# Adjacency thresholding by Sign with a unit scale, and activation-table warm-ups on the scalar queue of the fast path

A Trainium2 kernel in raw Bass, reviewed for correctness before it was run.

## The reference

~~~python
import numpy as np
import jax
import jax.numpy as jnp
def _softmax(x, axis=-1):
    return jax.nn.softmax(x, axis=axis)
def _gelu(x):
    return jax.nn.gelu(x, approximate=True)
def _silu(x):
    return jax.nn.silu(x)
def _sigmoid(x):
    return jax.nn.sigmoid(x)
def _layernorm(x, axis=-1, eps=1e-05):
    m = jnp.mean(x, axis=axis, keepdims=True)
    v = jnp.var(x, axis=axis, keepdims=True)
    return (x - m) / jnp.sqrt(v + eps)
def _scatter_add(tgt, idx, src, axis=0):
    return tgt.at[idx].add(src)
def _segment_sum(src, seg, n):
    return jax.ops.segment_sum(src, seg, n)
kernel_name = 'mk_adj_preln_d2_adj_r2_26a72e'
def setup_inputs(seed: int=0):
    np.random.seed(seed)
    _w = jnp.asarray
    def _rec_inputs():
        import jax
        import jax.numpy as jnp
        _gk = jax.random.key(seed)
        x = -0.000929 + 1 * jax.random.normal(jax.random.fold_in(_gk, 1), (8192, 128), jnp.float32)
        _a = jax.random.bernoulli(jax.random.fold_in(_gk, 2), 0.00195312, (8192, 8192))
        _a = jnp.logical_or(_a, jnp.swapaxes(_a, -1, -2))
        _a = jnp.logical_or(_a, jnp.eye(8192, dtype=bool))
        adj = _a.astype(jnp.int32)
        return (x, adj)
    x, adj = _rec_inputs()
    def _L0_gnn_setup():
        import jax, jax.numpy as jnp
        import numpy as np
        N = 4096
        IN = 128
        OUT = 128
        THR = 0.0001
        ALPHA = 0.2
        NEG = -1000000000.0
        key = jax.random.key(seed)
        k1, k2, k3, k4 = jax.random.split(key, 4)
        inp = jax.random.normal(k1, (N, IN), jnp.float32)
        W = jax.random.normal(k2, (IN, OUT), jnp.float32) * (1.414 * np.sqrt(2.0 / (IN + OUT)))
        a = jax.random.normal(k3, (2 * OUT, 1), jnp.float32) * (1.414 * np.sqrt(2.0 / (2 * OUT + 1)))
        adj = jax.random.randint(k4, (N, N), 0, 2, jnp.int32)
        return {'input': inp, 'W': W, 'a': a, 'adj': adj, 'M': N}
    _L0_gnn_all = _L0_gnn_setup()
    _L0_gnn_in = {k: v for k, v in _L0_gnn_all.items() if k in ('W', 'a')}
    del _L0_gnn_all
    def _L1_gnn_setup():
        import jax, jax.numpy as jnp
        import numpy as np
        ALPHA = 0.2
        NEG_INF = -9000000000000000.0
        key = jax.random.key(seed)
        k1, k2, k3, k4 = jax.random.split(key, 4)
        N, F_IN, F_OUT = (4096, 128, 128)
        h = jax.random.normal(k1, (N, F_IN), dtype=jnp.float32)
        adj = jax.random.randint(k2, (N, N), 0, 2, dtype=jnp.int32)
        W = jax.random.normal(k3, (F_IN, F_OUT), dtype=jnp.float32) * (1.414 / np.sqrt(F_IN))
        a = jax.random.normal(k4, (2 * F_OUT, 1), dtype=jnp.float32) * (1.414 / np.sqrt(2 * F_OUT))
        return {'h': h, 'adj': adj, 'W': W, 'a': a}
    _L1_gnn_all = _L1_gnn_setup()
    _L1_gnn_in = {k: v for k, v in _L1_gnn_all.items() if k in ('W', 'a')}
    del _L1_gnn_all
    return {'x': x, 'adj': adj, 'L0_gnn_W': _L0_gnn_in['W'], 'L0_gnn_a': _L0_gnn_in['a'], 'L1_gnn_W': _L1_gnn_in['W'], 'L1_gnn_a': _L1_gnn_in['a']}
def reference(x, adj, L0_gnn_W, L0_gnn_a, L1_gnn_W, L1_gnn_a):
    import jax
    import jax.numpy as jnp
    def _L0_gnn_ref(input, W, a, adj, M):
        import jax, jax.numpy as jnp
        import numpy as np
        N = 4096
        IN = 128
        OUT = 128
        THR = 0.0001
        ALPHA = 0.2
        NEG = -1000000000.0
        h = input @ W
        a_src = a[:OUT, 0]
        a_dst = a[OUT:, 0]
        e = jax.nn.leaky_relu((h[:M] @ a_src)[:, None] + (h @ a_dst)[None, :], negative_slope=ALPHA)
        valid = (adj[:M] > 0) & (h.sum(axis=1) != 0)[None, :]
        att = jax.nn.softmax(jnp.where(valid, e, NEG), axis=1)
        att = jnp.where(valid, att, 0.0)
        L = valid.sum(axis=1).astype(h.dtype)
        top = att.max(axis=1)
        attention = jnp.where(att >= THR, att, 0.0) * L[:, None]
        attention = jnp.where((top > THR)[:, None], attention, 0.0)
        h_prime = attention @ h
        return jax.nn.elu(h[:M] + h_prime)
    def _L1_gnn_ref(h, adj, W, a):
        import jax, jax.numpy as jnp
        import numpy as np
        ALPHA = 0.2
        NEG_INF = -9000000000000000.0
        Wh = h @ W
        F_out = W.shape[1]
        e_src = Wh @ a[:F_out, 0]
        e_dst = Wh @ a[F_out:, 0]
        e = jax.nn.leaky_relu(e_src[:, None] + e_dst[None, :], negative_slope=ALPHA)
        attention = jax.nn.softmax(jnp.where(adj > 0, e, NEG_INF), axis=1)
        h_prime = attention @ Wh
        return h_prime
    h = jnp.maximum(_layernorm(x, axis=-1), 0.0)
    x = x + _L0_gnn_ref(h, L0_gnn_W, L0_gnn_a, adj, 8192)
    h = jnp.maximum(_layernorm(x, axis=-1), 0.0)
    x = x + _L1_gnn_ref(h, adj, L1_gnn_W, L1_gnn_a)
    return x
_drawn_inputs = setup_inputs
def setup_inputs(seed=0):
    import zlib
    import numpy as np
    out = dict(_drawn_inputs(seed))
    spreads = {}
    factors = {'L1_gnn_a': 8.0}
    for name, (base, spread) in spreads.items():
        noise = np.random.default_rng([zlib.crc32(name.encode()), seed]).standard_normal(out[name].shape)
        drawn = base * np.exp(spread * noise) if base else spread * noise
        out[name] = jnp.asarray(drawn.astype(out[name].dtype))
    for name, factor in factors.items():
        out[name] = (out[name] * factor).astype(out[name].dtype)
    return out
~~~

## The kernel before

This version passed the check below.

Parts that the change does not touch are left out, as marked.

~~~python
from contextlib import ExitStack
import concourse.bass as bass
from concourse import mybir
ALU = mybir.AluOpType
ACT = mybir.ActivationFunctionType
AX = mybir.AxisListType
F32 = mybir.dt.float32
BF16 = mybir.dt.bfloat16
U8 = mybir.dt.uint8
U16 = mybir.dt.uint16
I32 = mybir.dt.int32
N = 8192
F = 128
P = 128
T = N // P
FZ = F + 1
HZ = F + 3
ALPHA = 0.2
THR = 1e-4
EPS = 1e-5
CH = 2048
NC = N // CH
SLOTS = 2
BP = P // 4
ADJS = 3
ACCS = 3
UJ = 8
U = T // UJ
UC = U // NC
Q = 16
QT = T // Q
QN = QT * P
XP = 8
XQ = 4
UN = 6
LEAD = 4
LOOPS = (T - LEAD) // UN
G = 8
GW = G * P
NG = T // G
BK = 4
HALVES = 2
COLS = 2
LC = N // BK // COLS
CT = T // COLS
SBT = 8
SUBS = CT // SBT
NSUB = T // SBT
PIECES = HALVES * BK * BK
ORDER = [3, 0, 1, 2, 4, 5, 6, 7]
KEPT = COLS * ORDER[0]
PASSES = list(range(NG * COLS)) + [KEPT + 1] + [COLS * g + c for g in ORDER[1:] for c in range(COLS)]
NA = 6
ER = 5
RING = 4
FOLDS = 8
CB = CH // P
STEEP = 200.0
FAST_SPREAD = 85.0
SHIFT = 30.0
MARGIN = 0.01
SMALL = 1e-30
NEVER = 1e30
def kernel_program(nc, x, adj, W0, a0, W1, a1, out):
    ctx = ExitStack()
    def sb(name, shape, dt=F32):
        return ctx.enter_context(nc.sbuf_tensor(name, shape, dt))
    def ps(name, cols):
        return ctx.enter_context(nc.psum_tensor(name, [P, cols], F32))
    sems = {}
    def sem(name):
        if name not in sems:
            sems[name] = ctx.enter_context(nc.semaphore(name))
        return sems[name]
    with ctx:
        arena = sb("arena", [P, 5 * N])
        def part(start, size):
            return arena[:, start:start + size]
        d_row = part(0, N)
# ... lines 80 to 84 left out
        h_all = sb("h_all", [P, T, HZ])
        half_step = sb("half_step", [P, 1])
        piece_rows = sb("piece_rows", [P, T * BK * COLS], I32)
        ident = sb("ident", [P, P])
        ones = sb("ones", [P, P])
        one_each = sb("one_each", [P, BP])
        a_three = sb("a_three", [P, 3])
        a_threes = [a_three, sb("a_three1", [P, 3])]
        W_exts = [sb(f"W_ext{i}", [P, F + 4]) for i in range(2)]
        WT = sb("WT", [P, P])[:]
# ... lines 95 to 97 left out
                                              ("mean", "var", "std", "rstd", "tmp", "invalid")]
        extremes = sb("extremes", [P, 3])[:]
        extreme = sb("extreme", [P, 1])
        extreme_diag = sb("extreme_diag", [P, 3])
        z_sums = sb("z_sums", [P, XP])
        z_sum_all = sb("z_sum_all", [P, 1])[:]
        verdict = sb("verdict", [P, 1])
        sd_next = sb("sd_next", [P, T, 3])
        rows_of = sb("rows_of", [P, BK, P])
        cnt = [sb(f"cnt{i}", [P, BK, G, COLS]) for i in range(2)]
        quarter_counts = sb("quarter_counts", [P, BK, G])
        inv = sb("inv", [P, G])
        fl = sb("fl", [P, G])
        mean_row = sb("mean_row", [P, F])
        sd_col = sb("sd_col", [P, T, 3])
        D_col = sb("D_col", [P, T])
        rho_col = sb("rho_col", [P, T])
        r_col = sb("r_col", [P, T])
        low_exp = sb("low_exp", [P, 2])
        at_risk = sb("at_risk", [P, T])
        path = sb("path", [P, 1], I32)
        lin = sb("lin", [P, T])
        top = sb("top", [P, 1])
        low = sb("low", [P, 1])
        base = sb("base", [P, 1])
        exp_bias = sb("exp_bias", [P, 3])
        flag = sb("flag", [P, 3])
        z_part = sb("z_part", [P, SLOTS, NC])
        cnt_part = sb("cnt_part", [P, SLOTS, NC])
        v_part = sb("v_part", [P, NC])
        v_top = sb("v_top", [P, 4])
        neg_m = sb("neg_m", [P, SLOTS])
        z_sum = sb("z_sum", [P, UN])
        n_edges = sb("n_edges", [P, UN])
        theta = sb("theta", [P, UN])
        scale = sb("scale", [P, UN])
        empty = sb("empty", [P, UN])
        x_res = rows_of[:, 0:ACCS, :]
        h_res = st[:].rearrange("p t k -> p (t k)").rearrange("p (b f) -> p b f", f=F)
        y = rows_of[:, ACCS, :]
        y_exp = WT
        rest = r_rows[:]
        x_out = piece_rows[:, 0:ACCS * F].bitcast(F32).rearrange("p (b f) -> p b f", f=F)
# ... lines 141 to 146 left out
        x_mid = nc.dram_tensor("x_mid", [N, F], F32, kind="Internal").ap()
        h_mid = nc.dram_tensor("h_mid", [N, F], F32, kind="Internal").ap()
        r_mid = nc.dram_tensor("r_mid", [1, N], F32, kind="Internal").ap()
        h1_mid = nc.dram_tensor("h1_mid", [NG - 1, P, GW], F32, kind="Internal").ap()
        d_mid = nc.dram_tensor("d_mid", [1, N], F32, kind="Internal").ap()
        edgesT = nc.dram_tensor("edgesT", [SUBS, P, SBT * GW], U8, kind="Internal").ap()
        packs = [part(h * CT * P, CT * P) for h in range(HALVES)]
        pack_bytes = [w.bitcast(U8).rearrange("p (a w k) -> p k a w", a=BK, k=BK) for w in packs]
        pack_words = [w.rearrange("p (a m j) -> p m a j", a=BK, j=BP) for w in packs]
        edges = part(2 * N, ER * SBT * GW // 4)
        edge_words = edges.rearrange("p (s b h i) -> p s h b i", s=ER, b=SBT, h=HALVES)
        edge_bytes = edges.bitcast(U8).rearrange("p (s b n k) -> p s b k n", s=ER, b=SBT, k=BK)
        edge_blocks = edges.bitcast(U8).rearrange("p (s w) -> p s w", s=ER)
        adj_in = [part(4 * N - (NA - i) * LC, LC).bitcast(I32) for i in range(NA)]
        assert 2 * N + ER * SBT * GW // 4 <= 4 * N - NA * LC
        adj_in_loaded = [sem(f"adj_in_loaded{i}") for i in range(NA)]
        masked = sem("masked")
        turned = sem("edges_turned")
# ... lines 165 to 233 left out
        TP = T // XP
# ... lines 235 to 256 left out
        def acc_tile(g, k):
            b = bank(g % 2 * (G // 2) + k // 2)
            return b[:, k % 2 * 256:k % 2 * 256 + FZ]
        def sums_of(g):
            four = bank(g % 2 * (G // 2), G // 2).rearrange("p (k c) -> p k c", c=256)
            return four[:, :, F]
# ... lines 263 to 266 left out
            r = r_ps if g == 0 else r_row[:, row * GW:(row + 1) * GW]
            return r.rearrange("p (k n) -> p k n", k=BK)
        def piece(n):
            g, c = divmod(PASSES[n // PIECES], COLS)
            r = n % PIECES
            h, k, a = r // (BK * BK), r // BK % BK, r % BK
            return g, c, h, k, a
        def load_piece(pool, n):
            g, c, h, k, a = piece(n)
            if n >= NA:
                pool.wait_ge(masked, n - NA + 1)
            column = ((g * G + 2 * k + h) * BK + a) * COLS + c
            pool.indirect_dma_start(adj_in[n % NA], None, adj_pieces,
                                    bass.IndirectOffsetOnAxis(ap=piece_rows[:, column:column + 1], axis=0))\
                .then_inc(adj_in_loaded[n % NA], 16)
        def mask_piece(act, n):
            g, c, h, k, a = piece(n)
            act.wait_ge(adj_in_loaded[n % NA], 16 * (n // NA + 1))
            if n >= PIECES and k == 0 and a == 0:
                act.wait_ge(turned, turn_number(n // PIECES - 1, h, SUBS - 1))
            into = cnt[g % 2][:, a, 2 * k + h, c:c + 1] if n < NG * COLS * PIECES else None
            nc.scalar.activation(pack_bytes[h][:, k, a], adj_in[n % NA], ACT.Sign, bias=half_step[:, 0:1], scale=STEEP,
                                 accum_out=into).then_inc(masked, 1)
        def turn_number(turn, h, s):
            return turn * HALVES * SUBS + h * SUBS + s + 1
        def place(turn, s):
            return (turn if turn < NG * COLS else turn + 1) * SUBS + s
        def slot(place):
            return place % ER
        def turn_edges(dve, turn, h, s):
            at = place(turn, s)
            if s == 0:
                dve.wait_ge(masked, turn * PIECES + (h + 1) * BK * BK)
            if at // SUBS in (KEPT + 1, KEPT + 2):
                dve.wait_ge(edges_stored, 16 * SUBS)
            nc.vector.transpose(edge_words[:, slot(at), h],
                                pack_words[h][:, s * SBT:(s + 1) * SBT])\
                .then_inc(turned, 1)
        def pool_fast(pool):
            steps = [0]
            def step(ins):
                steps[0] += 1
                ins.then_inc(index_made, 1)
# ... lines 310 to 391 left out
            sp.wait_ge(h1_stored, 16 * (NG - 1))
            sp.wait_ge(hr_ready, NG)
            sp.wait_ge(summed, NG * T)
            for i in range(NG - 1):
                sp.dma_start(h_all[:, part_of(1, i), 0:F], h1_mid[i].rearrange("p (t f) -> p t f", f=F))\
                    .then_inc(h1_loaded, 16)
            store_x(NG - 1)
            store_r(1)
            load_r(2, slice(0, N))
            sp.wait_ge(x_stored, 16 * NG)
            sp.wait_ge(z_turned[1], NG)
            for g in range(NG):
                load_residual(g)
                if g >= 1:
                    store_out(g - 1)
            store_out(NG - 1)
            sp.wait_ge(out_stored, 16 * BK * NG)
        def scalar_fast(act):
            def deviation(layer, no, c):
                act.wait_ge(var_ready[layer], no + 1)
                nc.scalar.activation(std[:, c], var[:, c], ACT.Sqrt).then_inc(std_ready[layer], 1)
            def keep_first_zT(i):
                act.wait_ge(z_turned[0], i + 1)
                if i >= 2:
                    act.wait_ge(h_done[0], 2 * (i - 1))
                nc.scalar.activation(zTs[i % 2], zT_ps(0, i), ACT.Relu).then_inc(zT_ready[0], 1)
            def keep_zT(i):
                act.wait_ge(z_turned[1], i + 1)
                nc.scalar.activation(yy, zT_ps(1, i), ACT.Relu, accum_out=z_sums[:, i:i + 1])\
                    .then_inc(zT_ready[1], 1)
            def keep_h(i):
                if i < NG - 1:
                    act.wait_ge(x_stored, 16 * (i + 1))
                for half in range(2):
                    act.wait_ge(h_done[1], 2 * i + half + 1)
                    ps = h_ps(1, i, half)
                    nc.scalar.activation(sd_next[:, half_of(i, half), :], ps[:, :, F:F + 3], ACT.Identity)\
                        .then_inc(sd_kept, 1)
                    into = tiles(ye)[:, half * TP // 2:(half + 1) * TP // 2, :] if i < NG - 1 \
                        else h_all[:, half_of(i, half), 0:F]
                    nc.scalar.activation(into, ps[:, :, 0:F], ACT.Identity).then_inc(h_kept[1], 1)
            def elu(g):
                act.wait_ge(acc_read, g + 1)
                if g >= 1:
                    act.wait_ge(h1_stored, 16 * g)
                nc.scalar.activation(ye, yy, ACT.Relu, scale=-1.0).then_inc(y_neg_ready, 1)
                act.wait_ge(y_neg_ready, g + 1)
                nc.scalar.activation(ye, ye, ACT.Exp, scale=-1.0).then_inc(y_exp_ready, 1)
            def make_hr(g):
                act.wait_ge(h_folded, g + 1)
                if g >= 1:
                    act.wait_ge(acc_read, g)
                for t in range(G):
                    b = g * G + t
                    last = nc.scalar.activation(tiles(hr)[:, t, :], h_all[:, b, 0:F], ACT.Identity,
                                                scale=D_inv[:, b:b + 1])
                last.then_inc(hr_ready, 1)
            def exps(layer):
                d = sds[layer][:, :, 1]
                act.wait_ge(lin_ready, layer + 1)
                nc.scalar.activation(r_col[:], lin[:], ACT.Exp, scale=ALPHA - 1.0).then_inc(r_ready, 1)
                nc.scalar.activation(D_col[:], d, ACT.Exp, scale=ALPHA, bias=exp_bias[:, 0:1])
                nc.scalar.activation(rho_col[:], d, ACT.Exp, scale=1.0 - ALPHA, bias=exp_bias[:, 1:2])\
                    .then_inc(exps_ready, 1)
                if layer == 0:
                    nc.scalar.activation(D_inv[:], d, ACT.Exp, scale=-ALPHA, bias=exp_bias[:, 2:3])
                    nc.scalar.activation(low_exp[:, 0:1], low[:], ACT.Exp, scale=ALPHA, bias=exp_bias[:, 0:1])
                    nc.scalar.activation(low_exp[:, 1:2], low[:], ACT.Exp, scale=1.0 - ALPHA, bias=exp_bias[:, 1:2])
            zT_at = {3: 0, 4: 1, 7: 2, 8: 3}
            for i in range(XP):
                load_x(act, i, 1)
            act.wait_ge(set_up, 1)
            deviation(0, 0, slice(0, T // 2))
            for i in range(PIECES):
                if i == 6:
                    deviation(0, 1, slice(T // 2, T))
                if i in zT_at:
                    keep_first_zT(zT_at[i])
                if i == PIECES - 2:
                    exps(0)
                mask_piece(act, i)
            for s in range(1, NG * COLS + 1):
                for i in range(PIECES):
                    if s % COLS == 0 and i == 8:
                        make_hr(s // COLS - 1)
                    if s % COLS == 0 and s >= 4 and i == 18:
                        deviation(1, s // COLS - 2, part_of(1, s // COLS - 2))
                    if s % COLS == 0 and s >= 4 and i == 29:
                        keep_zT(s // COLS - 2)
                    mask_piece(act, s * PIECES + i)
                    if s % COLS == 0 and s >= 4 and i == PIECES - 1:
                        keep_h(s // COLS - 2)
                    if s % COLS == 1 and s >= 3 and i == BK * BK:
                        elu((s - 3) // COLS)
            elu(NG - 1)
            deviation(1, NG - 1, part_of(1, NG - 1))
            keep_zT(NG - 1)
            keep_h(NG - 1)
            exps(1)
            for n in range((NG * COLS + 1) * PIECES, len(PASSES) * PIECES):
                mask_piece(act, n)
        def tensor_fast(pe):
            def join_counts(g):
                pe.wait_ge(quartered, g + 1)
                for a in range(BK):
                    last = nc.tensor.matmul(counts_at(g), rows_of[:, a, :], quarter_counts[:, a, :],
                                            start=False, stop=(a == BK - 1), skip_group_check=True)
                last.then_inc(counted, 1)
            def turn_W(layer):
                pe.wait_ge(w_loaded[layer], 48)
                if layer == 1:
                    pe.wait_ge(WT_ready, 1)
                nc.tensor.transpose(bank(6)[:, 0:P], W_exts[layer][:, 0:F], ident[:]).then_inc(W_turned, 1)
            def join_Wa(layer):
                pe.wait_ge(WT_ready, layer + 1)
                if layer == 1:
                    pe.wait_ge(W_ext_ready, 1)
                nc.tensor.matmul(bank(7)[:, 0:3], WT, a_threes[layer][:], start=True, stop=True).then_inc(Wa_done, 1)
# ... lines 510 to 528 left out
            def spread(layer):
                pe.wait_ge(extremes_ready, layer + 1)
                nc.tensor.transpose(spread_ps[0:3, 0:P], extremes, ident[:]).then_inc(extremes_turned, 1)
                pe.wait_ge(extreme_ready, layer + 1)
                nc.tensor.matmul(spread_ps[:, P:P + 3], ones[0:3, :], extreme_diag[0:3, :], start=True, stop=True)\
                    .then_inc(extreme_spread, 1)
                pe.wait_ge(diag_ready, layer + 1)
                for i in range(2):
                    c = slice(i * 512, (i + 1) * 512)
                    last = nc.tensor.matmul(r_ps[:, c], ones[:], r_diag[:, c], start=True, stop=True)
                last.then_inc(r_spread, 1)
                nc.tensor.transpose(rT_ps[0:T, 0:P], r_col[:], ident[:]).then_inc(r_turned, 1)
            def sum_tiles(layer, g):
                for j in range(T):
# ... lines 543 to 560 left out
                    elif g == 0 and j == 8:
# ... lines 562 to 564 left out
                        pe.wait_ge(risk_ready, 1)
                        nc.tensor.matmul(risk_ps[:, 0:1], ones[:], flag[:, 0:1], start=True, stop=True)\
                            .then_inc(risk_spread, 1)
            pe.wait_ge(ident_made, 2)
# ... lines 569 to 587 left out
        def vector_fast(dve):
# ... lines 589 to 629 left out
            def keep_zT(i):
                dve.wait_ge(z_turned[0], i + 1)
                if i >= 2:
                    dve.wait_ge(h_done[0], 2 * (i - 1))
                nc.vector.tensor_scalar(zTs[i % 2], zT_ps(0, i), 0.0, None, ALU.max).then_inc(zT_ready[0], 1)
            def keep_h(i):
                for half in range(2):
                    dve.wait_ge(h_done[0], 2 * i + half + 1)
                    nc.vector.tensor_copy(h_all[:, half_of(i, half), :], h_ps(0, i, half)).then_inc(h_kept[0], 1)
            def extreme_values(layer):
# ... lines 640 to 644 left out
                else:
                    dve.wait_ge(sd_kept, 2 * NG)
                nc.vector.tensor_reduce(extremes[:, 0:1], d, AX.X, ALU.max)
                if layer == 0:
                    nc.vector.tensor_scalar(invalid[:], sd[:, :, 2], 0.0, None, ALU.is_equal)
# ... lines 650 to 652 left out
                nc.vector.tensor_scalar(extremes[:, 1:2], extremes[:, 1:2], -1.0, None, ALU.mult)
                nc.vector.tensor_reduce(extremes[:, 2:3], invalid[:], AX.X, ALU.max).then_inc(extremes_ready, 1)
                dve.wait_ge(extremes_turned, layer + 1)
                link(nc.vector.tensor_reduce(extreme[0:3, :], spread_ps[0:3, 0:P], AX.X, ALU.max))
                nc.vector.tensor_scalar(extreme_diag[0:3, :], ident[0:3, 0:3], extreme[0:3, 0:1], None, ALU.mult)\
                    .then_inc(extreme_ready, 1)
# ... lines 659 to 664 left out
                if layer == 0:
                    nc.vector.tensor_scalar(exp_bias[:, 2:3], top[:], ALPHA, -SHIFT, ALU.mult, ALU.add)
                nc.vector.tensor_scalar(lin[:], sd[:, :, 0], top[:, 0:1], 0.0, ALU.add, ALU.max)\
                    .then_inc(lin_ready, 1)
            def diagonals(layer):
# ... lines 670 to 680 left out
            def judge(layer):
                link(nc.vector.tensor_tensor(flag[:, 2:3], top[:], low[:], ALU.subtract))
                link(nc.vector.tensor_scalar(flag[:, 2:3], flag[:, 2:3], FAST_SPREAD, None, ALU.is_gt))
                if layer == 0:
                    link(nc.vector.tensor_tensor(verdict[:], flag[:, 2:3], flag[:, 1:2], ALU.max))
                else:
                    link(nc.vector.tensor_tensor(flag[:, 2:3], flag[:, 2:3], flag[:, 1:2], ALU.max))
                    link(nc.vector.tensor_tensor(verdict[:], verdict[:], flag[:, 2:3], ALU.max))
                    dve.wait_ge(risk_spread, 1)
                    link(nc.vector.tensor_scalar(flag[:, 1:2], risk_ps[:, 0:1], 0.0, None, ALU.is_gt))
                    link(nc.vector.tensor_tensor(verdict[:], verdict[:], flag[:, 1:2], ALU.max))
                    nc.vector.tensor_copy(path[:], verdict[:])
            def fold(layer, i):
                D = D_col[:].rearrange("p (t o) -> p t o", o=1)
                if i == 0:
                    nc.vector.tensor_copy(h_all[:, :, F:FZ], D)
                c = slice(i * T // FOLDS, (i + 1) * T // FOLDS)
                nc.vector.tensor_tensor(h_all[:, c, 0:F], h_all[:, c, 0:F], D[:, c].to_broadcast([P, T // FOLDS, F]),
                                        ALU.mult).then_inc(h_folded, 1)
            def scales(g):
                mine = slice(g * G, (g + 1) * G)
                nc.vector.tensor_scalar(fl[:], r_col[:, mine], low_exp[:, 1:2], low_exp[:, 0:1], ALU.max, ALU.mult)
                dve.wait_ge(summed, (g + 1) * T)
                link(nc.vector.tensor_scalar(inv[:], sums_of(g), SMALL, 2.0, ALU.max, ALU.mult))
                nc.vector.scalar_tensor_tensor(at_risk[:, mine], sums_of(g), THR * 1.001, fl[:], ALU.mult, ALU.is_gt)
                link(nc.vector.reciprocal(inv[:], inv[:]))
                dve.wait_ge(counted, g + 1)
                link(nc.vector.scalar_tensor_tensor(inv[:], counts_at(g), float(N), inv[:], ALU.add, ALU.mult))
                dve.wait_ge(hr_ready, g + 1)
                if g >= 1:
                    dve.wait_ge(h_done[1], 2 * g)
            def scaled(g, k):
                cols = slice(k * F, (k + 1) * F)
                return nc.vector.scalar_tensor_tensor(yy[:, cols], acc_tile(g, k)[:, 0:F], inv[:, k:k + 1],
                                                      hr[:, cols], ALU.mult, ALU.add)
            def finish_0(g, step):
                if step == 0:
                    scales(g)
                elif step == 1:
                    for k in range(G // 2):
                        scaled(g, k)
                elif step == 2:
                    for k in range(G // 2, G):
                        last = scaled(g, k)
                    last.then_inc(acc_read, 1)
                elif step == 3:
                    dve.wait_ge(y_exp_ready, g + 1)
                    link(nc.vector.scalar_tensor_tensor(ye, ye, -1.0, yy, ALU.add, ALU.max))
                elif step == 4:
                    dve.wait_ge(xr_loaded, 16 * BK * (g + 1))
# ... lines 731 to 741 left out
            def finish_1(g):
                dve.wait_ge(summed, (NG + g + 1) * T)
                nc.vector.tensor_scalar(fl[:], sums_of(g), 0.0, None, ALU.is_le)
                link(nc.vector.tensor_scalar(inv[:], sums_of(g), SMALL, None, ALU.max))
                link(nc.vector.reciprocal(inv[:], inv[:]))
                dve.wait_ge(res_loaded, (g + 1) * 16)
                for k in range(G):
# ... lines 749 to 754 left out
                for k in range(G):
                    cols = slice(k * F, (k + 1) * F)
                    last = nc.vector.scalar_tensor_tensor(xo[:, cols], acc_tile(g, k)[:, 0:F], inv[:, k:k + 1],
                                                          xr[:, cols], ALU.mult, ALU.add)
                last.then_inc(acc_read, 1)
            def form_tiles(layer, g, between):
                for j in range(T):
# ... lines 762 to 768 left out
                    if m >= RING:
                        dve.wait_ge(summed, m - RING + 1)
                    nc.vector.scalar_tensor_tensor(wTs[m % RING].rearrange("p (k n) -> p k n", k=BK), r_of(layer, g),
                                                   rho_col[:, j:j + 1], edge_bytes[:, slot(m // SBT), j % SBT],
                                                   ALU.max, ALU.mult).then_inc(formed, 1)
                    between(j)
            def fold_next(layer, g, j):
                if g == 0 and j % (T // FOLDS) == 0 and j < T - T // FOLDS:
                    fold(layer, j // (T // FOLDS) + 1)
            def turn_next(layer, g, j):
                chunk = (layer * NG + g) * COLS + j // CT + 1
                turn = chunk if layer == 0 else chunk - 1
                if j % CT in turn_at and chunk != NG * COLS and turn < len(PASSES):
                    h, s = turn_at[j % CT]
                    at = place(turn, s)
                    if at >= ER:
                        dve.wait_ge(formed, (at - ER + 1) * SBT)
                    turn_edges(dve, turn, h, s)
            turn_at = {15: (0, 0), 17: (0, 1), 19: (0, 2), 24: (0, 3), 25: (1, 0), 27: (1, 1), 29: (1, 2), 31: (1, 3)}
            turn_late = {1: (1, 1), 3: (1, 2), 5: (1, 3)}
            finish_at = {5: 0, 7: 1, 9: 2, 34: 3, 36: 4, 37: 5, 44: 6, 45: 7, 46: 8}
            nc.vector.memset(half_step[:], -STEEP / 2)
            nc.vector.memset(a_threes[0][:, 2:3], 1.0)
            nc.vector.memset(a_threes[1][:, 2:3], 1.0)
            nc.vector.memset(ones[:], 1.0).then_inc(set_up, 1)
            link(nc.vector.memset(rows_of[:], 0.0))
            dve.wait_ge(ident_made, 2)
            link(nc.vector.tensor_reduce(one_each[:], ident[:].rearrange("p (b i) -> p i b", b=BK), AX.X, ALU.add))
            for a in range(BK):
                nc.vector.tensor_copy(rows_of[:, a, a * BP:(a + 1) * BP], one_each[:])
            keep_WT(0)
            for i in range(XP // 2):
                last = first_statistics(i)
            link(last)
            variance(0, slice(0, T // 2))
            first_statistics(4)
            inverse(0, 0, slice(0, T // 2))
            normalise(0, 0, x_part(0), x_part(0))
            normalise(0, 1, x_part(1), x_part(1))
            keep_WT(1)
            first_statistics(5)
            first_statistics(6)
            link(first_statistics(7))
# ... lines 812 to 866 left out
            for g in range(NG):
                if g == 1:
                    dve.wait_ge(r_loaded[2], 16)
                def between(j):
# ... lines 871 to 873 left out
                    if g == 0 and j == 2:
                        nc.vector.tensor_reduce(flag[:, 0:1], at_risk[:], AX.X, ALU.max).then_inc(risk_ready, 1)
                        link(nc.vector.tensor_reduce(z_sum_all, z_sums[:], AX.X, ALU.add))
                        nc.vector.tensor_scalar(mean_cols, ones[:], z_sum_all, 1.0 / N, ALU.mult, ALU.mult)\
                            .then_inc(mean_ready, 1)
                    if g == 0 and j == 12:
# ... lines 880 to 904 left out
        def general_prepare(layer, x_in, W_in, a_in):
# ... lines 906 to 917 left out
            WT = part(at, P)
# ... lines 919 to 963 left out
            TQ = T // XQ
# ... lines 965 to 981 left out
            def vector_rows(dve):
# ... lines 983 to 1027 left out
                d = sd_col[:, :, 1]
                nc.vector.tensor_reduce(extremes[:, 0:1], d, AX.X, ALU.max)
                if first:
                    nc.vector.tensor_scalar(invalid, sd_col[:, :, 2], 0.0, None, ALU.is_equal)
# ... lines 1032 to 1034 left out
                nc.vector.tensor_scalar(extremes[:, 1:2], extremes[:, 1:2], -1.0, None, ALU.mult)
                nc.vector.tensor_reduce(extremes[:, 2:3], invalid, AX.X, ALU.max).then_inc(extremes_ready, 1)
                nc.vector.scalar_tensor_tensor(d_valid, invalid, -NEVER, d, ALU.mult, ALU.add)\
                    .then_inc(d_valid_ready, 1)
                wait(dve, extremes_turned, 1, 1)
                link(nc.vector.tensor_reduce(extreme[0:3, :], ps_a[0:3, 0:P], AX.X, ALU.max))
                nc.vector.tensor_scalar(extreme_diag[0:3, :], ident[0:3, 0:3], extreme[0:3, 0:1], None, ALU.mult)\
                    .then_inc(extreme_ready, 1)
# ... lines 1043 to 1048 left out
                if not first:
                    wait(dve, hnT_ready, Q, Q)
                    link(nc.vector.tensor_reduce(hn_sum, hn_sums, AX.X, ALU.add))
                    nc.vector.tensor_scalar(mean_cols, ones[:], hn_sum, 1.0 / N, ALU.mult, ALU.mult)\
                        .then_inc(mean_ready, 1)
                    dve.wait_ge(mean_done, 1)
                    nc.vector.tensor_copy(mean_row[:], hn_ps[0][:, 0:F])
            def scalar_rows(act):
                def deviation(i):
                    c = slice(i * TQ, (i + 1) * TQ)
                    wait(act, var_ready, XQ, i + 1)
                    nc.scalar.activation(std[:, c], var[:, c], ACT.Sqrt).then_inc(std_ready, 1)
                def keep(q):
                    tiles = slice(q * QT, (q + 1) * QT)
# ... lines 1063 to 1077 left out
            def tensor_rows(pe):
# ... lines 1079 to 1105 left out
                wait(pe, extreme_ready, 1, 1)
                nc.tensor.matmul(ps_b[:, 0:3], ones[0:3, :], extreme_diag[0:3, :], start=True, stop=True)\
                    .then_inc(extreme_spread, 1)
                wait(pe, d_valid_ready, 1, 1)
# ... lines 1110 to 1117 left out
        def general_path(layer, x_in, x_to):
# ... lines 1119 to 1122 left out
            LK = 2 * NC
# ... lines 1124 to 1145 left out
            SHIFT_LINKS = 4
            TILE_LINKS = SHIFT_LINKS + (3 if first else 1)
            FINISH_LINKS = 3
            RES = 32 if first else 16
# ... lines 1150 to 1201 left out
            def scalar_rows(act):
# ... lines 1203 to 1208 left out
                def step(it, st):
                    for c in range(NC):
                        for u in range(c * UC, (c + 1) * UC):
                            move_unit(it, st, u)
                        if first and c == 1 and runs(st, 2):
                            wait(act, acc_read, it, 1, st - 1)
                            wait(act, rest_link, it, 2, (st - 3) * 2 + 1)
                            nc.scalar.activation(y_exp[:], y[:], ACT.Relu, scale=-1.0).then_inc(y_neg_ready, 1)
                            wait(act, y_neg_ready, it, 1, st - 1)
                            nc.scalar.activation(y_exp[:], y_exp[:], ACT.Exp, scale=-1.0).then_inc(y_exp_ready, 1)
                    if runs(st, 0):
                        wait(act, m_ready, it, 1, st + 1)
                        for c in range(NC):
                            w = weights[st % SLOTS][:, chunk(c)]
                            wait(act, lrelu_done, it, NC, st * NC + c + 1)
                            nc.scalar.activation(w, w, ACT.Exp, bias=neg_m[:, st % SLOTS:st % SLOTS + 1])\
                                .then_inc(e_ready, 1)
                steps(act, step)
# ... lines 1227 to 1259 left out
            def vector_rows(dve):
# ... lines 1261 to 1267 left out
                def probe(it, st, c):
# ... lines 1269 to 1273 left out
                    wait(dve, adj_used, it, LK, st * LK + c + 1)
                    nc.vector.tensor_reduce(v_part[:, c:c + 1], w, AX.X, ALU.max).then_inc(probe_link, 1)
                    wait(dve, probe_link, it, NC, st * NC + c + 1)
                    nc.vector.tensor_scalar(w, w, 0.0, None, ALU.is_gt, ALU.add,
                                            accum_out=cnt_part[:, st % SLOTS, c:c + 1]).then_inc(probed, 1)
                def shift(it, st):
                    wait(dve, probed, it, NC, (st + 1) * NC)
                    tlink(nc.vector.tensor_reduce(v_top[:, 0:1], v_part[:], AX.X, ALU.max), it, st, 1)
                    tlink(nc.vector.tensor_scalar(v_top[:, 1:2], v_top[:, 0:1], base[:, 0:1], None, ALU.add),
                          it, st, 2)
                    tlink(nc.vector.tensor_tensor(v_top[:, 2:3], v_top[:, 1:2],
                                                  sd_col[:, bass.ds(it * UN + st, 1), 0], ALU.add), it, st, 3)
                    tlink(nc.vector.scalar_tensor_tensor(v_top[:, 3:4], v_top[:, 2:3], ALPHA, v_top[:, 2:3],
                                                         ALU.mult, ALU.max), it, st, 4)
                    nc.vector.tensor_scalar(neg_m[:, st % SLOTS:st % SLOTS + 1], v_top[:, 3:4], -1.0, -MARGIN,
                                            ALU.mult, ALU.add).then_inc(m_ready, 1)
                def lrelu(it, st, c):
# ... lines 1291 to 1293 left out
                    wait(dve, lrelu_link, it, NC, st * NC + c + 1)
                    nc.vector.scalar_tensor_tensor(w, w, ALPHA, w, ALU.mult, ALU.max).then_inc(lrelu_done, 1)
                def mask(it, st, c):
                    w = weights[st % SLOTS][:, chunk(c)]
                    wait_adj(dve, it, st, NC + c)
                    wait(dve, e_ready, it, NC, st * NC + c + 1)
                    nc.vector.scalar_tensor_tensor(w, adj_buf[(st * LK + NC + c) % ADJS], 0.0, w, ALU.max, ALU.min,
                                                   accum_out=z_part[:, st % SLOTS, c:c + 1]).then_inc(adj_used, 1)
                def row_sums(it, st):
# ... lines 1303 to 1318 left out
                def finish(it, st):
# ... lines 1320 to 1323 left out
                    wait(dve, summed, it, U, (g + 1) * U)
                    flink(nc.vector.tensor_scalar(scale[:, b], z, SMALL, None, ALU.max), it, st, 1)
                    flink(nc.vector.reciprocal(scale[:, b], scale[:, b]), it, st, 2)
                    no = g // ACCS
                    dve.wait_ge(res_loaded[g % ACCS], it * (UN // ACCS * RES) + (no + 1) * RES)
                    if first:
                        flink(nc.vector.tensor_tensor(scale[:, b], scale[:, b], n_edges[:, b], ALU.mult), it, st, 3)
                        wait(dve, y_exp_ready, it, 1, g)
                        nc.vector.scalar_tensor_tensor(y[:], a[:, 0:F], scale[:, b], h_res[:, g % ACCS],
                                                       ALU.mult, ALU.add).then_inc(acc_read, 1)
                        return
                    if no >= 1:
                        dve.wait_ge(stored[g % ACCS], it * (UN // ACCS * 16) + no * 16)
                    flink(nc.vector.tensor_scalar(empty[:, b], z, 0.0, None, ALU.is_le), it, st, 3)
                    nc.vector.scalar_tensor_tensor(x_out[:, g % ACCS], a[:, 0:F], scale[:, b], x_res[:, g % ACCS],
                                                   ALU.mult, ALU.add).then_inc(acc_read, 1)
                    wait(dve, acc_read, it, 1, g + 1)
# ... lines 1341 to 1371 left out
                dve.wait_ge(d_loaded, 16)
                nc.vector.tensor_scalar(row2, d_row, base[:, 0:1], 0.0, ALU.subtract, ALU.max).then_inc(row_link, 1)
                dve.wait_ge(row_link, 1)
                steps(dve, step)
# ... lines 1376 to 1427 left out
_INS = ['x', 'adj', 'L0_gnn_W', 'L0_gnn_a', 'L1_gnn_W', 'L1_gnn_a']
_OUTS = [((8192, 128), 'float32')]
def kernel(**inputs):
# ... lines 1431 to 1436 left out
    for name in _INS:
        a = _np.ascontiguousarray(inputs[name])
        arrays[f"in_{name}_dram"] = a
        args.append(nc.dram_tensor(f"in_{name}_dram", a.shape, _mybir.dt.from_np(a.dtype), kind="ExternalInput").ap())
    for i, (shape, dtype) in enumerate(_OUTS):
        dt = _mybir.dt.from_np(_np.dtype(dtype))
        args.append(nc.dram_tensor(f"out_{i}_dram", shape, dt, kind="ExternalOutput").ap())
# ... lines 1444 to 1448 left out
~~~

## The change

The adjacency pieces are turned into 0/1 bytes by a Sign activation. The change drops the large scale and biases by minus one half, so that Sign sees adj - 0.5 and the edge count is still recovered from the accumulated signs with a factor of two. Four one-column activations of Sqrt or Exp are added on the scalar queue just before phases that need another activation table. The table is then resident, or being loaded, while the queue waits for its real operands.

~~~diff
--- before.py
+++ after.py
@@ -54,9 +54,9 @@
 ER = 5
 RING = 4
 FOLDS = 8
 CB = CH // P
-STEEP = 200.0
+HALF = 0.5
 FAST_SPREAD = 85.0
 SHIFT = 30.0
 MARGIN = 0.01
 SMALL = 1e-30
@@ -115,8 +115,9 @@
         r_col = sb("r_col", [P, T])
         low_exp = sb("low_exp", [P, 2])
         at_risk = sb("at_risk", [P, T])
         path = sb("path", [P, 1], I32)
+        warm = sb("warm", [P, 4])
         lin = sb("lin", [P, T])
         top = sb("top", [P, 1])
         low = sb("low", [P, 1])
         base = sb("base", [P, 1])
@@ -284,9 +285,9 @@
             act.wait_ge(adj_in_loaded[n % NA], 16 * (n // NA + 1))
             if n >= PIECES and k == 0 and a == 0:
                 act.wait_ge(turned, turn_number(n // PIECES - 1, h, SUBS - 1))
             into = cnt[g % 2][:, a, 2 * k + h, c:c + 1] if n < NG * COLS * PIECES else None
-            nc.scalar.activation(pack_bytes[h][:, k, a], adj_in[n % NA], ACT.Sign, bias=half_step[:, 0:1], scale=STEEP,
+            nc.scalar.activation(pack_bytes[h][:, k, a], adj_in[n % NA], ACT.Sign, bias=half_step[:, 0:1],
                                  accum_out=into).then_inc(masked, 1)
         def turn_number(turn, h, s):
             return turn * HALVES * SUBS + h * SUBS + s + 1
         def place(turn, s):
@@ -409,8 +410,10 @@
         def scalar_fast(act):
             def deviation(layer, no, c):
                 act.wait_ge(var_ready[layer], no + 1)
                 nc.scalar.activation(std[:, c], var[:, c], ACT.Sqrt).then_inc(std_ready[layer], 1)
+            def warm_up(i, function):
+                nc.scalar.activation(warm[:, i:i + 1], ones[:, 0:1], function)
             def keep_first_zT(i):
                 act.wait_ge(z_turned[0], i + 1)
                 if i >= 2:
                     act.wait_ge(h_done[0], 2 * (i - 1))
@@ -460,12 +463,14 @@
             zT_at = {3: 0, 4: 1, 7: 2, 8: 3}
             for i in range(XP):
                 load_x(act, i, 1)
             act.wait_ge(set_up, 1)
+            warm_up(0, ACT.Sqrt)
             deviation(0, 0, slice(0, T // 2))
             for i in range(PIECES):
                 if i == 6:
                     deviation(0, 1, slice(T // 2, T))
+                    warm_up(1, ACT.Exp)
                 if i in zT_at:
                     keep_first_zT(zT_at[i])
                 if i == PIECES - 2:
                     exps(0)
@@ -483,9 +488,11 @@
                         keep_h(s // COLS - 2)
                     if s % COLS == 1 and s >= 3 and i == BK * BK:
                         elu((s - 3) // COLS)
             elu(NG - 1)
+            warm_up(2, ACT.Sqrt)
             deviation(1, NG - 1, part_of(1, NG - 1))
+            warm_up(3, ACT.Exp)
             keep_zT(NG - 1)
             keep_h(NG - 1)
             exps(1)
             for n in range((NG * COLS + 1) * PIECES, len(PASSES) * PIECES):
@@ -700,9 +707,9 @@
             def scales(g):
                 mine = slice(g * G, (g + 1) * G)
                 nc.vector.tensor_scalar(fl[:], r_col[:, mine], low_exp[:, 1:2], low_exp[:, 0:1], ALU.max, ALU.mult)
                 dve.wait_ge(summed, (g + 1) * T)
-                link(nc.vector.tensor_scalar(inv[:], sums_of(g), SMALL, 2.0, ALU.max, ALU.mult))
+                link(nc.vector.tensor_scalar(inv[:], sums_of(g), SMALL, 1.0 / HALF, ALU.max, ALU.mult))
                 nc.vector.scalar_tensor_tensor(at_risk[:, mine], sums_of(g), THR * 1.001, fl[:], ALU.mult, ALU.is_gt)
                 link(nc.vector.reciprocal(inv[:], inv[:]))
                 dve.wait_ge(counted, g + 1)
                 link(nc.vector.scalar_tensor_tensor(inv[:], counts_at(g), float(N), inv[:], ALU.add, ALU.mult))
@@ -786,9 +793,9 @@
                     turn_edges(dve, turn, h, s)
             turn_at = {15: (0, 0), 17: (0, 1), 19: (0, 2), 24: (0, 3), 25: (1, 0), 27: (1, 1), 29: (1, 2), 31: (1, 3)}
             turn_late = {1: (1, 1), 3: (1, 2), 5: (1, 3)}
             finish_at = {5: 0, 7: 1, 9: 2, 34: 3, 36: 4, 37: 5, 44: 6, 45: 7, 46: 8}
-            nc.vector.memset(half_step[:], -STEEP / 2)
+            nc.vector.memset(half_step[:], -HALF)
             nc.vector.memset(a_threes[0][:, 2:3], 1.0)
             nc.vector.memset(a_threes[1][:, 2:3], 1.0)
             nc.vector.memset(ones[:], 1.0).then_inc(set_up, 1)
             link(nc.vector.memset(rows_of[:], 0.0))
~~~

## The check

The check is the build for the chip, then a run in the instruction-level simulator with its race detector on. The run must end, and the outputs must be finite and agree with the reference within bounds. The ways it can end:

A. it passes
B. a data race: two accesses to the same memory (SBUF, PSUM or DRAM) that nothing orders, a PSUM bank conflict among them
C. a semaphore race: a wait that different increments can meet, or an increment or clear that is not ordered with a wait and can change what the wait sees
D. deadlock or hang: instructions wait on each other for ever, whether the build finds the cycle, the simulator stops, or the run times out
E. NaN or inf turns up in an output or on the way
F. wrong values: finite, but they differ from the reference by more than the check allows
G. a read of memory that was never written or still holds another tile's data, or an access out of bounds
H. the build refuses the kernel: no space, an operand or instruction that the hardware rules do not allow, or a check of the builder such as low-precision accumulation
I. the chip stops the program with an error

## The review, before the run

**Numerics of the mask.** The old argument was 200·adj - 100. The new one is adj - 0.5, from `bias=half_step[:, 0:1]` and the default scale. The reference builds `adj` from booleans cast to int32, so the argument was -100 or +100 and is now -0.5 or +0.5. Sign gives -1 or +1 in both versions. `pack_bytes[h][:, k, a]` therefore receives the same uint8 conversions of -1 and +1 that the passing version wrote. The default scale is already relied on by `nc.scalar.activation(w, w, ACT.Exp, bias=...)`.

**Edge counts.** `accum_out=into` sums the signs, giving edges minus non-edges. `scales` adds `float(N)` to `counts_at(g)` and divides by twice the row sum. The factor was 2.0 and is now `1.0 / HALF` = 2.0. A row with d edges still yields (2d - N + N)/2 = d. The sums are integers of at most 8192 in magnitude, exact in fp32.

**`half_step`.** VectorE writes it with `memset(half_step[:], -HALF)`, ahead of the `ones` memset that raises `set_up`. ScalarE passes `act.wait_ge(set_up, 1)` before its first mask. The order and the count are unchanged.

**Reads by the warm-ups.** `warm_up` reads `ones[:, 0:1]`. The memset of all of `ones` itself carries `.then_inc(set_up, 1)`. `warm_up(0, ACT.Sqrt)` stands after the wait for `set_up`, and the other three come later on the same queue. The read is therefore ordered and initialised. No shown code writes `ones` again; the remaining uses are reads by matmul and VectorE.

**Writes by the warm-ups.** `warm` is a separate allocation `[P, 4]`, and indices 0 to 3 each write their own column once. No shown code reads it, and no other engine touches it. Leaving out a semaphore creates no unordered pair. The inputs are 1.0, so the outputs are 1 and e, both finite.

**Semaphores and progress.** The warm-ups neither wait nor increment. `std_ready`, `zT_ready`, `masked`, `y_exp_ready` and the rest keep their counts. `deviation(0, 1, ...)` still falls at i == 6, before `keep_first_zT(2)` at i == 7, and each warm-up only adds a short instruction to an in-order queue. No cycle can form. The ring of six `adj_in` buffers still uses `masked >= n - NA + 1` for reuse and `16 * (n // NA + 1)` for arrival.

**Activation tables.** The Trainium skill's ScalarE activation page says loads are placed by the compiler before each activation that needs one, and that a switch costs about 2.7 µs. The warm-ups only move the place of a switch. Sign was already interleaved with Sqrt and Exp in the version that passed. If a table is switched again between the warm-up and its use, only time is lost.

**PSUM.** No bank or accumulation flag changes. `sums_of(g)` is read by the same instruction behind the same `summed` wait.

**Build.** This deserves the least trust. `arena` takes 163840 bytes per partition and `h_all` takes 64·131·4 = 33536, together 197376. The other tensors bring the total to about 212 KB. The SBUF page of the Trainium skill gives roughly 208 KiB usable, which is 212992 bytes. `warm` adds 16 bytes, or somewhat more if allocations are padded. The old layout fitted, but omitted declarations prevent an exact margin. The sum points to a few hundred bytes at best, perhaps much less.

Another build risk is a leftover `STEEP` in an omitted line, which would raise a NameError. All three shown occurrences (definition, mask, memset) are replaced, and none of the general path that is shown uses `half_step`. `HALF` collides with no shown name. The operand shapes `[P, 1]` to `[P, 1]` in fp32 are legal, and Sqrt and Exp without an explicit bias already occur.

The suspicions about values, order and liveness are closed by the lines quoted. Only the space margin cannot be settled exactly.

A 0.91, B 0.015, C 0.005, D 0.01, E 0.005, F 0.015, G 0.005, H 0.03, I 0.005

Forecast: A

## The result

The version passed the check. It also gave the right result on a Trainium2 chip.

## An earlier try

An earlier version of this change failed with a data race:

~~~text
RaceCondition: Single-core race (core 0)
WRITE(warm) without proper synchronization with prior op WRITE(warm) which is Activation instruction #697, but this WRITE is only synchronized with Activation instructions through #696.
Prior Instruction I-1595 : ACT Activation out=[dt.float32@warm_set:[[1, 128], [1, 1]]] in=[dt.float32@ones_set:[[128, 128], [1, 1]], 0, 1, 0] func=ActivationFunctionType.Sqrt 
Current Instruction I-1598 : ACT Activation out=[dt.float32@warm_set:[[1, 128], [1, 1]]] in=[dt.float32@ones_set:[[128, 128], [1, 1]], 0, 1, 0] func=ActivationFunctionType.Exp 
~~~

From that version to this one:

~~~diff
--- before.py
+++ after.py
@@ -110,19 +110,19 @@
         fl = sb("fl", [P, G])
         mean_row = sb("mean_row", [P, F])
         sd_col = sb("sd_col", [P, T, 3])
         D_col = sb("D_col", [P, T])
         rho_col = sb("rho_col", [P, T])
         r_col = sb("r_col", [P, T])
         low_exp = sb("low_exp", [P, 2])
         at_risk = sb("at_risk", [P, T])
         path = sb("path", [P, 1], I32)
-        warm = sb("warm", [P, 1])
+        warm = sb("warm", [P, 4])
         lin = sb("lin", [P, T])
         top = sb("top", [P, 1])
         low = sb("low", [P, 1])
         base = sb("base", [P, 1])
         exp_bias = sb("exp_bias", [P, 3])
         flag = sb("flag", [P, 3])
         z_part = sb("z_part", [P, SLOTS, NC])
         cnt_part = sb("cnt_part", [P, SLOTS, NC])
         v_part = sb("v_part", [P, NC])
@@ -405,20 +405,20 @@
                 load_residual(g)
                 if g >= 1:
                     store_out(g - 1)
             store_out(NG - 1)
             sp.wait_ge(out_stored, 16 * BK * NG)
         def scalar_fast(act):
             def deviation(layer, no, c):
                 act.wait_ge(var_ready[layer], no + 1)
                 nc.scalar.activation(std[:, c], var[:, c], ACT.Sqrt).then_inc(std_ready[layer], 1)
-            def call(function):
-                nc.scalar.activation(warm[:], ones[:, 0:1], function)
+            def warm_up(i, function):
+                nc.scalar.activation(warm[:, i:i + 1], ones[:, 0:1], function)
             def keep_first_zT(i):
                 act.wait_ge(z_turned[0], i + 1)
                 if i >= 2:
                     act.wait_ge(h_done[0], 2 * (i - 1))
                 nc.scalar.activation(zTs[i % 2], zT_ps(0, i), ACT.Relu).then_inc(zT_ready[0], 1)
             def keep_zT(i):
                 act.wait_ge(z_turned[1], i + 1)
                 nc.scalar.activation(yy, zT_ps(1, i), ACT.Relu, accum_out=z_sums[:, i:i + 1])\
                     .then_inc(zT_ready[1], 1)
@@ -458,24 +458,24 @@
                     .then_inc(exps_ready, 1)
                 if layer == 0:
                     nc.scalar.activation(D_inv[:], d, ACT.Exp, scale=-ALPHA, bias=exp_bias[:, 2:3])
                     nc.scalar.activation(low_exp[:, 0:1], low[:], ACT.Exp, scale=ALPHA, bias=exp_bias[:, 0:1])
                     nc.scalar.activation(low_exp[:, 1:2], low[:], ACT.Exp, scale=1.0 - ALPHA, bias=exp_bias[:, 1:2])
             zT_at = {3: 0, 4: 1, 7: 2, 8: 3}
             for i in range(XP):
                 load_x(act, i, 1)
             act.wait_ge(set_up, 1)
-            call(ACT.Sqrt)
+            warm_up(0, ACT.Sqrt)
             deviation(0, 0, slice(0, T // 2))
             for i in range(PIECES):
                 if i == 6:
                     deviation(0, 1, slice(T // 2, T))
-                    call(ACT.Exp)
+                    warm_up(1, ACT.Exp)
                 if i in zT_at:
                     keep_first_zT(zT_at[i])
                 if i == PIECES - 2:
                     exps(0)
                 mask_piece(act, i)
             for s in range(1, NG * COLS + 1):
                 for i in range(PIECES):
                     if s % COLS == 0 and i == 8:
                         make_hr(s // COLS - 1)
@@ -483,21 +483,21 @@
                         deviation(1, s // COLS - 2, part_of(1, s // COLS - 2))
                     if s % COLS == 0 and s >= 4 and i == 29:
                         keep_zT(s // COLS - 2)
                     mask_piece(act, s * PIECES + i)
                     if s % COLS == 0 and s >= 4 and i == PIECES - 1:
                         keep_h(s // COLS - 2)
                     if s % COLS == 1 and s >= 3 and i == BK * BK:
                         elu((s - 3) // COLS)
             elu(NG - 1)
-            call(ACT.Sqrt)
+            warm_up(2, ACT.Sqrt)
             deviation(1, NG - 1, part_of(1, NG - 1))
-            call(ACT.Exp)
+            warm_up(3, ACT.Exp)
             keep_zT(NG - 1)
             keep_h(NG - 1)
             exps(1)
             for n in range((NG * COLS + 1) * PIECES, len(PASSES) * PIECES):
                 mask_piece(act, n)
         def tensor_fast(pe):
             def join_counts(g):
                 pe.wait_ge(quartered, g + 1)
                 for a in range(BK):
~~~

## Why

The deciding place is the small tensor `warm`. An earlier try declared it `[P, 1]`, and all four warm-ups wrote that one column. It failed with a race between two writes of `warm`, both on ScalarE, one Sqrt and one Exp.

**Which pair raced.** The message calls the earlier write Activation instruction #697. The early warm-ups lie near the start of the queue, so they do not fit. With T=64, G=8, NG=8 and 32 pieces per pass, the queue before the third warm-up holds 17·32 = 544 masks. It also holds 64 `make_hr` activations, 28 from `keep_h` and some tens of others. The total is about 680, or 696 with the eight `load_x` calls, which start two DMAs each.

The ids agree with this. Between I-1595 and I-1598 there is room for two instructions, and `deviation(1, NG - 1, ...)` consists of one wait and one activation. The racing pair is therefore the Sqrt after `elu(NG - 1)` and the Exp after that deviation.

**Why that pair was unordered.** The last activation before the Sqrt is the Exp of `elu(NG - 1)`, which raises `y_exp_ready`. VectorE waits for it in `finish_0`: `dve.wait_ge(y_exp_ready, g + 1)`. Its later work leads to `var_ready[1]`, although some of those lines are omitted.

When ScalarE passes `act.wait_ge(var_ready[layer], no + 1)`, it is ordered after everything through #696. The warm-up Sqrt is the next instruction, raises nothing, and lies outside that chain. Queue order alone did not satisfy the detector for two writes of the same bytes.

**Why this version holds.** `warm` is now `[P, 4]`, and `warm[:, i:i + 1]` is written with 0, 1, 2 and 3, once each; the second call stands inside the loop over `PIECES`, but under `if i == 6:`. No two writes share a byte. No shown line reads `warm`, so there is nothing left to order. Giving the last Exp index 2 again would bring back the same pair (not run).

**The reads.** Each warm-up reads `ones[:, 0:1]`. The memset of `ones` carries `.then_inc(set_up, 1)`, and `warm_up(0, ACT.Sqrt)` stands after `act.wait_ge(set_up, 1)`. Moving that call above the wait would leave the read unordered against the memset (not run).

**The mask.** `adj` is 0 or 1, so Sign now sees -0.5 or +0.5 where it saw -100 or +100. The signs are the same, so the bytes and the accumulated sums should be the same. A bias of -1.0 would have put edges at exactly zero (not run).

**The count.** Accumulated signs plus `float(N)` give twice the edge count. The divisor `1.0 / HALF` is 2.0, as before.

That link holds only by value. The factor of two comes from the distance between -1 and +1, not from the threshold. With `HALF = 0.25` the mask would stay right, but the counts in `scales` would come out halved (not run).

**Progress and space.** The warm-ups neither wait nor increment, so no count moved. The build accepted the extra tensor.

**Not settled.** No timing is shown, so whether the warm-ups hide any table load is open. The omitted lines between the last `elu` and `var_ready[1]` are inferred from the detector's "only synchronized with Activation instructions through #696".

## On a chip

The simulator's pass leaves open whether the right activation table is active at each Sqrt, Exp and Sign: the Trainium skill's page on ScalarE activation LUTs says a function missing from the active set gives a wrong, smooth-looking result without a fault, which the compiler's placement of loads normally prevents. The reported right result on a Trainium2 chip answers this for the activations whose results reached the output of the tested run. Nothing shown says whether the warm-ups save time.

## The review in hindsight

The forecast was right. The step that decided it is "indices 0 to 3 each write their own column once", followed by "Leaving out a semaphore creates no unordered pair". The earlier try confirms that this was the live question: with one shared column, the same calls were a reported race.

One gap is the treatment of `warm`. The review gave least trust to SBUF space, which the omitted lines left open, and passed over `warm` in a few lines. It did not say what the four columns protect against: two writes by one engine to the same bytes, with no completion that orders them.

The code would have shown this. Between the third and fourth warm-ups stands only `deviation(1, NG - 1, ...)`, whose wait was raised by work that depends on the last `elu` and not on the warm-up itself.

The numbers for the mask and the edge count were worked out correctly. The review did not note that `1.0 / HALF` ties a factor from Sign's range to a threshold that merely happens to match it.

## What to carry to other kernels

When dummy instructions are added for a side effect, check their output as carefully as a real one: two writes of one scratch column by the same engine were reported as a race, although nothing read the column. Either give each such write its own bytes or order the writes by a wait or an explicit drain. A wait between two instructions does not by itself order them: check that the chain behind it passes through the completion of the first one, or of a later compute instruction on the same in-order engine. A trailing nop or a DMA issued from the same queue is no such completion. Here the chain ended one instruction too early.
